# A change to a kernel

A Trainium2 kernel in raw Bass. Each change is traced through the code before it is run; then its result is given, and at the end why.

## The inputs

From the reference program:

~~~python
kernel_name = 'mk_vit_tower_d2_tok_img256_r4_281842'
~~~

The reference program's inputs, by name, type and shape:

~~~text
x: float32 [16, 64, 128, 64]
L0_tok_W: float32 [64, 1152]
L0_attn_qkv_w: float32 [192, 64]
L0_attn_qkv_b: float32 [192]
L0_attn_proj_w: float32 [64, 64]
L0_attn_proj_b: float32 [64]
L0_attn_bias_table: float32 [104]
L0_ffn_route_id: int32 [64]
L0_ffn_Wi: float32 [128, 64]
L0_ffn_bi: float32 [128]
L0_ffn_Wr: float32 [2, 16, 128, 128]
L0_ffn_br: float32 [2, 16, 128]
L0_ffn_Ws: float32 [2, 1, 128, 128]
L0_ffn_bs: float32 [2, 1, 128]
L0_ffn_Wo: float32 [64, 128]
L0_ffn_bo: float32 [64]
L1_attn_qkv_w: float32 [192, 64]
L1_attn_proj_w: float32 [64, 64]
L1_attn_proj_b: float32 [64]
L1_ffn_Wg: float32 [64, 8]
L1_ffn_bg: float32 [8]
L1_ffn_W1: float32 [8, 64, 128]
L1_ffn_b1: float32 [8, 128]
L1_ffn_W2: float32 [8, 128, 64]
L1_ffn_b2: float32 [8, 64]
~~~

## The kernel

This version passes the check below. Parts that the changes do not touch are left out, as marked.

~~~python
from contextlib import ExitStack
import concourse.bass as bass
from concourse import mybir
F32 = mybir.dt.float32
BF16 = mybir.dt.bfloat16
I32 = mybir.dt.int32
ALU = mybir.AluOpType
ACT = mybir.ActivationFunctionType
AX = mybir.AxisListType
B, C, T, V_LEN = 16, 64, 128, 64
N_TOK = 1024
P = 128
JT = N_TOK // P
H, HD = 8, 8
HID = 128
E = 8
G = 4
EPS = 1e-5
PARTS = 3
PROD = PARTS * PARTS * HD
WINDOW = 7
K_MAX = 96
K_NAT = 96
K_ALL = K_MAX + PARTS
UNITS = 16
HEAD_GROUPS = [(0, 1, 2, 3, 4, 5, 6, 7)]
ROWS_H = 0
HEADS = 4
SUPER = 32
SUPERS = 4
N_ACC = SUPERS // 2
LEAD = 14
TURN = 5
RING_USES = SUPER + 1
TILES = 8
ATTN = SUPERS * SUPER
DMA_QK = (PARTS + 1) * PARTS * 16
DMA_MAX = HEADS * 16
N_TILES = 2 * B * ATTN
FAR = 2.0 ** 100
SIDE_BANKS = {
    "TOKA": ((1,), (0,)), "TOKB": ((0,),), "TOKC": ((0,),), "TR": ((0,),), "QK": ((0, 1),), "QV": ((0, 1),),
    "CT": ((0,), (1,)), "OTR": ((0,),), "PROJ": ((0, 1),), "H1": ((0, 1),), "L0": ((0,), (1,)),
    "L1": ((0,), (1,)), "WO": ((0,),), "GATE": ((0, 1),), "MT": ((0,),), "OUT": ((0,),), "FY0": ((1,),),
}
class Lin:
    def __init__(self, k, c):
        self.k, self.c = k, c
    def __add__(self, n):
        return Lin(self.k + n.k, self.c + n.c) if isinstance(n, Lin) else Lin(self.k, self.c + n)
    __radd__ = __add__
    def __sub__(self, n):
        return self + (-n)
    def __mul__(self, n):
        return Lin(self.k * n, self.c * n)
    __rmul__ = __mul__
def side_parts(stages):
    for name, b, *more in stages:
        n = {"RL": 4 * PARTS, "SCR": 1 + PARTS}.get(name, max(len(SIDE_BANKS.get(name, ())), 1))
        for k in range(n):
            yield (name, b, k, k == n - 1, *more)
def buffer_of(a, b):
    if isinstance(b, int):
        if (a, b) == (0, 0):
            return 1
        if (a, b) == (1, B - 1):
            return 0
    return a
def loads_before(a, b):
    if isinstance(b, int):
        if (a, b) == (0, 0):
            return 0
        if (a, b) == (1, B - 1):
            return b
    return b - 1 if a == 0 else b + 1
def tiles_before_free(a, b):
    if a == 0:
        return 0 if isinstance(b, int) and b == 0 else (2 * b - 2) * ATTN
    return 2 * b * ATTN if isinstance(b, int) and b == B - 1 else (2 * b + 1) * ATTN
def side_schedule(r, f1, f2, f3, first=False, last=False):
    at = {n: [] for n in range(2 * ATTN)}
    def put(n, name, b, *more, every=2):
        for k, part in enumerate(side_parts([(name, b, *more)])):
            at[n + every * k].append(part)
    def middle_of(b, n):
        for dn, name, *more in ((0, "CT"), (5, "OTR"), (8, "PROJ", 0), (11, "LN1", "a"),
                                (17, "LN2", "a"), (18, "BO"), (25, "TR", "a"), (28, "H1"), (32, "L0"),
                                (38, "L1"), (44, "WO"), (47, "LN1", "1"), (53, "LN2", "1"),
                                (61, "TR", "1"), (64, "QK", 1), (68, "QV", 1)):
            put(n + dn, name, b, *more)
    def short_middle_of(b, n):
        for dn, name, *more in ((0, "CT"), (4, "OTR"), (6, "PROJ", 0), (8, "LN1", "a"),
                                (12, "LN2", "a"), (12, "BO"), (18, "TR", "a"), (20, "H1"), (22, "L0"),
                                (26, "L1"), (30, "WO"), (32, "LN1", "1"), (36, "LN2", "1"),
                                (42, "TR", "1"), (44, "QK", 1), (46, "QV", 1), (54, "SCR", 1),
                                (54, "VC", 1), (58, "RL", 1)):
            put(n + dn, name, b, *more, every=0 if name in ("SCR", "RL") else 2)
    if first:
        put(0, "ZK", 1)
        short_middle_of(r, 4)
        put(72, "HO0", r + 1)
    else:
        put(2, "SCR", r, 1)
        put(3, "VC", r, 1)
        put(16, "RL", r, 1)
    if f2:
        put(4, "LX", r + 2, 0)
    if f1:
        put(4, "CT", r - 1)
        put(10, "OTR", r - 1)
        put(13, "PROJ", r - 1, 1)
        put(16, "LN1", r - 1, "m")
        put(22, "LN2", r - 1, "m")
        put(30, "TR", r - 1, "m")
        put(33, "GATE", r - 1)
        put(40, "RANK", r - 1)
        put(44, "MT", r - 1)
        put(48, "FW", r - 1)
        for k in range(E + 1):
            put(51 + 3 * k, f"FY{k}", r - 1)
        put(82, "OUT", r - 1)
    if f2:
        put(78, "TOKA", r + 2)
        put(83, "LX", r + 2, 1)
        put(97, "TOKB", r + 2)
        put(102, "TOKC", r + 2)
        put(105, "LN1", r + 2, "0")
        put(111, "LN2", r + 2, "0")
        put(119, "TR", r + 2, "0")
        put(122, "QK", r + 2, 0)
        put(126, "QV", r + 2, 0)
        put(131, "VC", r + 2, 0)
        put(135, "SCR", r + 2, 0)
        put(144, "RL", r + 2, 0)
        put(232, "HO0", r + 2)
    if f3:
        put(96, "WCL", r + 1)
        put(120, "WCA", r + 1)
        if last:
            put(130, "ZK", 0)
            short_middle_of(r + 1, 135)
        else:
            middle_of(r + 1, 133)
    put(150, "HO1", r)
    for parts in at.values():
        banks = [bk for x in parts if x[0] in SIDE_BANKS for bk in SIDE_BANKS[x[0]][x[2]]]
        assert len(banks) == len(set(banks)), parts
    return at
def program_phases():
    start = [("TOKA", 0), ("LX", 0, 1), ("TOKB", 0), ("TOKC", 0), ("LN1", 0, "0"),
             ("LN2", 0, "0"), ("TR", 0, "0"), ("QK", 0, 0), ("QV", 0, 0), ("SCR", 0, 0),
             ("VC", 0, 0), ("RL", 0, 0), ("HO0", 0)]
    first = {n: [] for n in range(ATTN)}
    for n, *stages in ((0, ("LX", 1, 0)), (8, ("TOKA", 1), ("LX", 1, 1)), (16, ("TOKB", 1)),
                       (20, ("TOKC", 1)), (24, ("LN1", 1, "0")), (30, ("LN2", 1, "0")),
                       (38, ("TR", 1, "0")), (44, ("QK", 1, 0), ("WCL", 0)), (50, ("QV", 1, 0)),
                       (54, ("SCR", 1, 0), ("VC", 1, 0)), (62, ("RL", 1, 0)), (80, ("WCA", 0))):
        for k, part in enumerate(side_parts(stages)):
            first[n + 2 * k].append(part)
    ending = side_schedule(B - 1, True, False, False)
    last = {n: [] for n in range(ATTN)}
    end = []
    for n in sorted(ending):
        for x in ending[n]:
            if x[0] in ("SCR", "VC", "RL"):
                continue
            if n < ATTN:
                last[n].append(x)
            else:
                end.append(x)
    f1 = side_schedule(B, True, False, False)
    end += [x for n in sorted(f1) for x in f1[n] if x[0] not in ("SCR", "VC", "RL", "HO1")]
    return [
        ("serial", None, 0, list(side_parts(start))),
        ("first", None, 0, first),
# ... lines 176 to 182 left out
LOOP_FROM, LOOP_TO = 2, B - 2
def side_counts(side, before):
    found, now = {}, dict(before)
    steps = side if isinstance(side, dict) else {0: side}
    for s in sorted(steps):
        for n, (name, _, k, is_last, *_) in enumerate(steps[s]):
            found[s, n] = dict(now)
            if is_last:
                now[name] = now.get(name, 0) + 1
            if name in SIDE_BANKS:
                for bk in SIDE_BANKS[name][k]:
                    now[f"bank{bk}"] = now.get(f"bank{bk}", 0) + 1
    return found, now
NAMES = ["LX", "TOKA", "TOKB", "TOKC", "LN1", "LN2", "TR", "QK", "QV", "SCR", "VC", "RL", "HO0", "HO1",
         "CT", "OTR", "ZK", "PROJ", "BO", "H1", "L0", "L1", "WO", "GATE", "RANK", "MT", "OUT", "WCL", "WCA",
         "bank0", "bank1", "FW"] + [f"FY{k}" for k in range(E + 1)]
def counted_phases():
# ... lines 200 to 224 left out
def before_phase(kind, it):
    if kind == "first":
        return None
    if kind == "last":
        return 1, B - 2
    return (0, 0) if isinstance(it, int) and it == 0 else (1, it - 1)
def tower_kernel(nc, x, w_dft, dft, const, onehot, qk_w, v_w, pw, qk_scale, wi, routed, shared, wo, bo,
                 table, route, wg, w1, b2, w2, out):
    with ExitStack() as ctx:
        def sb(name, shape, dt=F32):
            return ctx.enter_context(nc.sbuf_tensor(name, shape, dt))
        def bank(name):
            return ctx.enter_context(nc.psum_tensor(name, [P, 512], F32))
        def sem(name):
            return ctx.enter_context(nc.semaphore(name))
        QA = [sb(f"q_rows{a}", [K_ALL, H, N_TOK], BF16) for a in (0, 1)]
        KA = [sb(f"k_rows{a}", [K_ALL, H, N_TOK], BF16) for a in (0, 1)]
        VZ = [sb(f"v_padded{a}", [P, JT, H, 32]) for a in (0, 1)]
# ... lines 243 to 245 left out
        mres = sb("max_residue", [P, 2, HEADS, 4])
        mpart = sb("max_parts", [P, 2, HEADS, PARTS, 4], BF16)
        mrow = sb("max_rows", [PARTS * 4 * HEADS, 2, P], BF16)
        acc_sb = sb("acc_sb", [P, N_TOK])
        xt = sb("x_rows", [P, 8, 256])
        xe = sb("x_edge", [P, V_LEN])
# ... lines 252 to 254 left out
        XT = sb("ln_rows", [P, 512])
        Vn = sb("v_natural", [P, JT, 64])
        rec = sb("reciprocals", [P, 2, 4, H])
        OT = sb("attn_or_mask_rows", [P, 512])
        MTf = OT
        WC = sb("group_weights", [P, G, 2, HID + 1])
        WS = sb("shared_weights", [P, 2, HID + 1])
        HE = sb("hidden", [P, E, N_TOK])
        AB, QF = HE[:, 4, :], HE[:, 5, :]
        PT = HE[:, 6:8, :].rearrange("p e n -> p (e n)").bitcast(BF16)[:, 0:PARTS * N_TOK]\
            .rearrange("p (i n) -> p i n", i=PARTS)
        yacc = sb("y_sum", [P, 512])
        gs = sb("gate_scores", [P, JT, E])
# ... lines 268 to 271 left out
        CT = sb("const", [P, P + 200])
# ... lines 273 to 279 left out
        WQK = [sb(f"w_qk{a}", [P, P]) for a in (0, 1)]
        WV = [sb(f"w_v{a}", [P, 64]) for a in (0, 1)]
        WP = [sb(f"w_proj{a}", [P, 64]) for a in (0, 1)]
        scl = sb("qk_scale", [P, 1])
        bqk = [sb(f"b_qk{a}", [P, 1]) for a in (0, 1)]
        bv = [sb(f"b_v{a}", [P, 64]) for a in (0, 1)]
        bp = [sb(f"b_proj{a}", [P, 64]) for a in (0, 1)]
        bi = sb("b_in", [P, 1])
        bg = sb("b_gate", [P, E])
        b1 = sb("b_1", [P, E])
        MS = sb("mask_far", [P, E, HID], BF16)
        WI = sb("w_in", [P, HID])
        WO = sb("w_out", [P, 64])
        bob = sb("b_out", [P, 64])
        WG = sb("w_gate", [P, E])
        W1 = sb("w_1", [P, E, HID])
        W2 = sb("w_2", [P, E, 64])
        B2 = sb("b_2", [P, 64])
        dftc = sb("dft", [18, 16])
        T3 = sb("bias_table", [WINDOW, WINDOW])
        routes = sb("routes", [1, B * G], I32)
        scr = [nc.dram_tensor(f"q_scratch{a}", (PARTS, 64, N_TOK), BF16, kind="Internal").ap()
               for a in (0, 1)]
        scr_k = [nc.dram_tensor(f"k_scratch{a}", (H, PARTS, HD, N_TOK), BF16, kind="Internal").ap()
                 for a in (0, 1)]
        NAT = [bank("nat0"), bank("nat1"), bank("nat2")]
        ST = [bank("st0"), bank("st1")]
        ACC = bank("acc")
        SIDE = [bank("side0"), bank("side1")]
        s_dft = sem("dft_in")
        s_dma, s_dve, s_pool, s_pe, s_act = (sem(n) for n in
                                             ("set_dma", "set_dve", "set_pool", "set_pe", "set_act"))
        nat_ready, nat_free, negm_ready = sem("nat_ready"), sem("nat_free"), sem("negm_ready")
        mchain, parts_ready, keys_clear = sem("mchain"), sem("parts_ready"), sem("keys_clear")
        maxrow_in = [sem("maxrow_in0"), sem("maxrow_in1")]
        st_ready, exp_done, pv_done = sem("st_ready"), sem("exp_done"), sem("pv_done")
        acc_free = sem("acc_free")
        side_full = [sem("side_full0"), sem("side_full1")]
        side_free = [sem("side_free0"), sem("side_free1")]
        x_in, x_used, edge_in, ab_ready = sem("x_in"), sem("x_used"), sem("edge_in"), sem("ab_ready")
        h0n_ready, h1n_ready, ho0, ho1 = sem("h0n_ready"), sem("h1n_ready"), sem("ho0"), sem("ho1")
        ln_d, ln_p, xt_ready, xt_used = sem("ln_d"), sem("ln_p"), sem("xt_ready"), sem("xt_used")
        qk_act, split_p, vn_ready, vc_done = sem("qk_act"), sem("split_p"), sem("vn_ready"), sem("vc_done")
        scr_out = sem("scr_out")
        qk_in = [sem("qk_in0"), sem("qk_in1")]
        tail_d, hres, rec_ready = sem("tail_d"), sem("hres"), sem("rec_ready")
        bo_done, hid_ready, wc_in, wc_ready = sem("bo_done"), sem("hid_ready"), sem("wc_in"), sem("wc_ready")
# ... lines 327 to 331 left out
        PHASES = counted_phases()
        block = ctx.enter_context(nc.Block())
        def counter(reg):
            def at(n):
                if isinstance(n, Lin):
                    if n.k:
                        assert n.k * LOOP_FROM + n.c > 0 and n.k > 0, (n.k, n.c)
                        return reg[0] * n.k + n.c
                    n = n.c
                return max(n, 0)
            return at
        def run_phases(eng, reg, body):
            for kind, it, n0, side, found in PHASES:
                if kind == "loop":
                    with eng.Fori(LOOP_FROM, LOOP_TO) as r:
                        reg[0] = r
                        body("pair", it, n0, side, found)
                else:
                    body(kind, it, n0, side, found)
        def over(n, d):
            return Lin(n.k // d, n.c // d) if isinstance(n, Lin) else n // d
        def n_tiles(kind):
            return 2 * ATTN if kind == "pair" else ATTN
        def vc_index(a, b):
            if a == 1:
                return 2 * b + 3 if isinstance(b, Lin) or b < B - 1 else 2 * b + 2
            return 2 * b if isinstance(b, Lin) or b > 0 else 1
        HALVES = (slice(0, 64), slice(64, P))
        ON = sq
        N_SET_DMA = [0]
        SET_DVE, SET_POOL, SET_PE, SET_ACT = 14, 8, 2, 0
        @block.sync
        def _(eng):
            reg = [None]
            at = counter(reg)
            def alone(_):
                eng.sem_inc(sp_passed, 1)
            n_dma = [0]
            def load(dst, src, done=s_dma):
                eng.dma_start(dst, src).then_inc(done, 16)
                n_dma[0] += 16 if done is s_dma else 0
            def load_x(b, half):
                item = x[b if isinstance(b, int) else reg[0] * b.k + b.c]
                for hh in range(2):
                    eng.dma_start(xt[64 * hh:64 * hh + 64, :, :],
                                  item.rearrange("c (m h j) v -> c m h (j v)", h=2, j=4)
                                  [:, 8 * half:8 * half + 8, hh]).then_inc(x_in, 16)
                if half == 0:
                    for hh in range(2):
                        eng.dma_start(xe[64 * hh:64 * hh + 64, :], item[:, T - 1, :]).then_inc(edge_in, 16)
# ... lines 382 to 388 left out
            for c7 in range(WINDOW):
                load(T3[c7:c7 + 1, :], table[WINDOW - 1 - c7:2 * WINDOW - 1 - c7].unsqueeze(0))
            load(scl[:, :], qk_scale)
            twice = (slice(0, 64), slice(64, P))
            for half in twice:
                load(WI[half, :], wi[0:64])
                load(WG[half, :], wg[0:64])
                load(W1[half, :, :], w1[0:64])
                for a in (0, 1):
                    load(WQK[a][half, :], qk_w[a, 0:64])
                    load(WV[a][half, :], v_w[a, 0:64])
                    for c in range(HEADS):
                        for g in range(2):
                            row, head = half.start + HD * (2 * c + g), HD * (HEADS * g + c)
                            load(WP[a][row:row + HD, :], pw[a, head:head + HD])
            load(WO[:, :], wo)
            load(bob[:, :], bo.unsqueeze(0).to_broadcast([P, 64]))
            load(WS[:, :, :], shared)
            load(W2[:, :, :], w2)
            load(bi[:, :], wi[64].unsqueeze(1))
            load(bg[:, :], wg[64:65].to_broadcast([P, E]))
            for e in range(E):
                load(b1[:, e:e + 1], w1[64, e].unsqueeze(1))
            for a in (0, 1):
                load(bqk[a][:, :], qk_w[a, 64].unsqueeze(1))
                load(bv[a][:, :], v_w[a, 64:65].to_broadcast([P, 64]))
                load(bp[a][:, :], pw[a, 64:65].to_broadcast([P, 64]))
            load(routes[:, :], route.unsqueeze(0))
            N_SET_DMA[0] = n_dma[0]
            eng.wait_ge(s_dve, SET_DVE)
# ... lines 419 to 422 left out
            for a in (1, 0):
                for s in range(PARTS):
                    row = PROD + WINDOW * s
                    load(QA[a][row:row + WINDOW, :, :],
                         hot[0:WINDOW, :].unsqueeze(1).to_broadcast([WINDOW, H, N_TOK]))
                    load(KA[a][row:row + WINDOW, :, :],
                         PT[0:WINDOW, s, :].unsqueeze(1).to_broadcast([WINDOW, H, N_TOK]))
            N_SET_DMA.append(n_dma[0])
            eng.wait_ge(s_dma, n_dma[0])
            def max_dma(kind, it, n0, q, last=False):
                a, b, g, half = super_of(kind, it, q)
                v0 = over(n0, SUPER)
                turn = RING_USES * (v0 + q + 1) + (0 if last else TURN)
                alone(eng.wait_ge(nat_free, at(turn + 1)))
                for hh in range(HEADS):
                    eng.dma_start(QA[buffer_of(a, b)][K_MAX:K_ALL, HEADS * g + hh, half * 512:half * 512 + 512],
                                  mrow[4 * PARTS * hh:4 * PARTS * hh + 4 * PARTS, q % 2, :])\
                        .then_inc(maxrow_in[q % 2], 16)
            def side_stage(stage, n, tile=0):
                name, b, k, _, *more = stage
                if name in ("RL", "SCR") and tile:
                    alone(eng.wait_ge(st_ready, tile))
                if name == "LX":
                    half = more[0]
                    alone(eng.wait_ge(x_used, at(2 * b + half)))
                    load_x(b, half)
                elif name == "SCR":
                    u = buffer_of(more[0], b)
                    if k == 0:
                        alone(eng.wait_ge(split_p, at(4 * (n["SCR"] + 1))))
                        alone(eng.wait_ge(qk_in[u], at(DMA_QK * loads_before(more[0], b))))
                        eng.dma_start(scr[u].rearrange("i p n -> p i n"), PT[0:64, :, :]).then_inc(scr_out, 16)
                    else:
                        eng.dma_start(scr_k[u][:, k - 1], PT[64:P, k - 1, :]).then_inc(scr_out, 16)
                elif name == "RL":
                    a = more[0]
                    u = buffer_of(a, b)
                    if k == 0:
                        alone(eng.wait_ge(scr_out, at(16 * (1 + PARTS) * (n["RL"] + 1))))
                        alone(eng.wait_ge(st_ready, at(tiles_before_free(a, b))))
                        if a == 1 and b in (0, B - 1):
                            alone(eng.wait_ge(keys_clear, 1 if b == 0 else 2))
                    i, j = k // (PARTS + 1), k % (PARTS + 1)
                    if j < PARTS:
                        row = PARTS * HD * i + HD * j
                        eng.dma_start(QA[u][row:row + HD, :, :],
                                      scr[u][i, 0:64, :].rearrange("(h d) n -> d h n", d=HD))\
                            .then_inc(qk_in[u], 16)
                    else:
                        eng.dma_start(KA[u][PARTS * HD * i:PARTS * HD * (i + 1), :, :],
                                      scr_k[u].rearrange("h j d n -> (j d) h n")).then_inc(qk_in[u], 16)
                elif name == "WCL":
                    alone(eng.wait_ge(hid_ready, at(6 * b)))
                    for g in range(G):
                        idx = b * G + g if isinstance(b, int) else reg[0] * (b.k * G) + (b.c * G + g)
                        e = eng.value_load(routes[0:1, bass.ds(idx, 1)], min_val=0, max_val=15)
                        eng.dma_start(WC[:, g, :, :], routed[bass.ds(e, 1)].squeeze(0)).then_inc(wc_in, 16)
                elif name == "OUT":
                    item = b if isinstance(b, int) else reg[0] * b.k + b.c
                    alone(eng.wait_ge(out_ready, at(b + 1)))
                    eng.dma_start(out[item].rearrange("(p j) d -> p j d", j=JT), ot[:, :, :])\
                        .then_inc(out_dma, 16)
            def body(kind, it, n0, side, found):
                if kind == "serial":
                    for k, stage in enumerate(side):
                        side_stage(stage, found[0, k])
                    return
                if kind == "first":
                    max_dma(kind, it, n0, 0)
# ... lines 492 to 502 left out
        def _(eng):
# ... lines 504 to 520 left out
            def side_bank(n, k, use=0, passed=None):
                eng.wait_ge(side_free[k], at(n[f"bank{k}"] + use))
                if passed is not None:
                    eng.sem_inc(passed, 1)
                return SIDE[k]
            def natural(n, rows, w, cols):
                both = side_bank(n, 0), side_bank(n, 1)
                for j in range(4):
                    for par, half in enumerate(HALVES):
                        mm = eng.matmul(both[par][:, j * cols:j * cols + cols], rows[half, j * P:j * P + P],
                                        w[half, :], start=(j == 0), stop=True, skip_group_check=True)
                        if j == 3:
                            mm.then_inc(side_full[par], 1)
            def tok_block(n, dst, cols, rhs):
                for j in range(4):
                    mm = eng.matmul(dst[:, 0:cols], Wf[:, j, :, :].rearrange("p a o -> p (a o)"), rhs(j),
                                    start=(j == 0), stop=(j == 3))
                return mm
            def side_stage(stage, n, tile, slot):
# ... lines 540 to 560 left out
                elif name == "TR":
# ... lines 562 to 567 left out
                    mm.then_inc(side_full[0], 1)
                elif name == "QK":
                    eng.wait_ge(xt_ready, at(n["TR"]))
                    both = side_bank(n, 0), side_bank(n, 1)
# ... lines 572 to 664 left out
            def turn(n0, q, last=False):
                place = 0 if last else TURN
                v = over(n0, SUPER) + q
                eng.wait_ge(parts_ready, at(v))
                eng.wait_ge(nat_free, at(RING_USES * v + place - len(NAT) + 1))
                eng.matmul(NAT[place % len(NAT)][0:PARTS * 4 * HEADS, 0:P],
                           mpart[:, (q - 1) % 2, :, :, :].rearrange("p h i q -> p (h i q)"),
                           ident_b[:, :], start=True, stop=True).then_inc(nat_ready, 1)
            def nat(kind, it, n0, m):
                q, j = m // SUPER, m % SUPER
                a, b, g, half = super_of(kind, it, q)
                u = buffer_of(a, b)
                if q % SUPERS == 0 and j == 0:
                    eng.wait_ge(qk_in[u], at(DMA_QK * (loads_before(a, b) + 1)))
                place = j + (j >= TURN)
                eng.wait_ge(nat_free, at(RING_USES * (over(n0, SUPER) + q) + place - len(NAT) + 1))
                h, c, kh = HEADS * g + j // 8, half * 512 + j % 8 // 2 * P, j % 2
                eng.matmul(NAT[place % len(NAT)][:, :], QA[u][0:K_NAT, h, c:c + P],
                           KA[u][0:K_NAT, h, kh * 512:kh * 512 + 512], start=True, stop=True)\
                    .then_inc(nat_ready, 1)
            def hidden_out(side, found, n, back):
                for name, b, *_ in side.get(n, ()):
                    if name == "FW":
                        eng.wait_ge(he_ready, at(2 * E * (b + 1) - back))
            def scores(kind, it, n0, n, side, found):
# ... lines 690 to 697 left out
                t, h = i // HEADS, HEADS * g + i % HEADS
                eng.matmul(ST[n % 2][:, :], KA[u][0:K_ALL, h, t * P:t * P + P],
                           QA[u][0:K_ALL, h, half * 512:half * 512 + 512], start=True, stop=True)\
                    .then_inc(st_ready, 1)
            def pv(a, b, g, n0, first_tile):
# ... lines 703 to 750 left out
        def _(eng):
# ... lines 752 to 756 left out
            def full(n, k, use=0):
                eng.wait_ge(side_full[k], at(n[f"bank{k}"] + use + 1))
                return SIDE[k]
            by_patch = AB[:, :].rearrange("p (j v n) -> p j v n", j=JT, n=2)
            def by_parity(tile, par):
                return tile.rearrange("p (j a q) -> p a j q", j=4, a=2)[:, par]
            def half_patches(bk, half):
                v = bk[:, :].rearrange("p (m v) -> p m v", m=8)
                eng.activation(by_patch[0:64, :, :, half], v[0:64], ACT.Copy)
                if half == 1:
                    eng.activation(by_patch[64:P, JT - 1, :, 0], v[64:P, 0, :], ACT.Copy)
                return eng.activation(by_patch[64:P, 0:JT - 1, :, half], v[64:P, 1:8, :], ACT.Copy)
            def side_stage(stage, n):
# ... lines 770 to 788 left out
                elif name == "TR":
# ... lines 790 to 793 left out
                    eng.sem_inc(xt_ready, 1)
                elif name == "QK":
                    eng.wait_ge(split_p, at(4 * n["QK"]))
                    eng.wait_ge(y_ready, at(n["FY8"]))
                    for par in range(2):
# ... lines 799 to 828 left out
                            if ll == 0 else \
                            HE[:, 0, :].rearrange("p (j g q) -> p j g q", j=JT, g=G)[:, :, g, :]
                        ins = eng.activation(dst, bk[:, c:c + 256].rearrange("p (j q) -> p j q", j=JT),
                                             ACT.Relu, bias=WC[:, g, ll, HID:HID + 1])
                    ins.then_inc(side_free[k], 1)
                    eng.wait_ge(side_free[k], at(n[f"bank{k}"] + 1))
                    eng.sem_inc(hid_ready, 1)
                elif name == "MT":
                    eng.wait_ge(hres, at(n["PROJ"]))
                    bk = full(n, 0)
                    eng.activation(MTf[:, :], bk[:, :], ACT.Copy)
                    eng.activation(MTb[:, :], bk[:, :], ACT.Copy).then_inc(side_free[0], 1)
                    eng.wait_ge(side_free[0], at(n["bank0"] + 1))
                    eng.sem_inc(mt_ready, 1)
            def hidden(b, n, slot):
                eng.wait_ge(h1n_ready, at(n["WO"]))
                eng.wait_ge(y_ready, at(b))
                eng.wait_ge(h0n_ready, at(n["TOKC"]))
                eng.wait_ge(scr_out, at(16 * (1 + PARTS) * n["QK"]))
                for e in range(E):
                    both = SIDE if e % 2 == 0 else (ST[slot % 2], ST[(slot + 1) % 2])
                    for par in range(2):
                        eng.wait_ge(fw_ready, at(2 * E * b + 2 * e + par + 1))
                        eng.activation(HE[:, e, par * 512:par * 512 + 512], both[par][:, :], ACT.Gelu,
                                       bias=b1[:, e:e + 1]).then_inc(he_ready, 1)
                eng.wait_ge(he_ready, at(2 * E * (b + 1)))
                eng.sem_inc(xt_used, 1)
            def acc_out(half, n0, q):
                if q % SUPERS == 1:
                    eng.wait_ge(tail_d, at(2 * (over(n0, ATTN) + q // SUPERS)))
                eng.wait_ge(pv_done, at(over(n0 + SUPER * (q + 1), HEADS)))
                eng.activation(acc_sb[:, half * 512:half * 512 + 512], ACC[:, :], ACT.Copy)\
                    .then_inc(acc_free, 1)
            def body(kind, it, n0, side, found):
                if kind == "serial":
                    for k, stage in enumerate(side):
                        if stage[0] == "FW":
# ... lines 866 to 888 left out
        def _(eng):
# ... lines 890 to 892 left out
            def step(ins):
                ins.then_inc(s_dve, 1)
                done[0] += 1
                eng.wait_ge(s_dve, done[0])
            for tile in (QA[0], KA[0]):
                ins = eng.memset(tile[64:K_ALL, :, :], 0.0)
            step(ins)
            step(eng.memset(KA[0][K_MAX:K_ALL, :, :], 1.0))
            eng.wait_ge(s_dma, N_SET_DMA[0])
            eng.wait_ge(s_pe, 2)
# ... lines 903 to 918 left out
            for half in HALVES:
                for e in range(E):
                    at_e = slice(half.start, half.start + E)
                    ins = eng.tensor_scalar(MS[at_e, e, :],
                                            ident[at_e, half.start + e:half.start + e + 1].to_broadcast([E, HID]),
                                            FAR, None, ALU.mult)
            step(ins)
# ... lines 926 to 929 left out
            step(ins)
            step(eng.tensor_copy(PT[0:WINDOW, 0, :], biasf))
            step(eng.tensor_tensor(biasf, biasf, PT[0:WINDOW, 0, :], ALU.subtract))
            step(eng.tensor_copy(PT[0:WINDOW, 1, :], biasf))
            step(eng.tensor_tensor(PT[0:WINDOW, 2, :], biasf, PT[0:WINDOW, 1, :], ALU.subtract))
            for ll in range(2):
                ins = eng.tensor_tensor(WS[:, ll, 0:HID], WS[:, ll, 0:HID], ident, ALU.add)
# ... lines 937 to 941 left out
            def full(n, k, use=0):
                eng.wait_ge(side_full[k], at(n[f"bank{k}"] + use + 1))
                return SIDE[k]
            def nat3(bk):
                return bk[:, :].rearrange("p (j c) -> p j c", j=JT)
            def nat4(bk, cols):
                return bk[:, 0:4 * cols].rearrange("p (j c) -> p j c", j=4)
            def passed_both(n):
                for par in range(2):
                    eng.wait_ge(side_free[par], at(n[f"bank{par}"] + 1))
            def side_stage(stage, n):
                name, b, k, is_last, *more = stage
                if name == "ZK":
                    eng.wait_ge(st_ready, ATTN if b == 1 else ATTN * (2 * B - 2))
                    eng.memset(KA[b][64:K_MAX, :, :], 0.0).then_inc(keys_clear, 1)
                elif name == "TOKC":
                    eng.wait_ge(ho0, at(b))
# ... lines 959 to 976 left out
                elif name == "QV":
                    eng.wait_ge(vc_done, at(n["QV"]))
                    for par in range(2):
                        bk = full(n, par)
                        eng.tensor_tensor(Vn[:, par::2, :], nat4(bk, 64),
                                          bv[more[0]][:, :].unsqueeze(1).to_broadcast([P, 4, 64]), ALU.add)\
                            .then_inc(side_free[par], 1)
                    passed_both(n)
                    eng.sem_inc(vn_ready, 1)
                    eng.sem_inc(xt_used, 1)
                elif name == "CT":
                    bk = full(n, k)
                    eng.wait_ge(hres, at(n["CT"]))
                    heads = bk[:, :].rearrange("p (j h d) -> p j h d", j=4, d=16)
                    eng.reciprocal(rec[:, k, :, :], heads[:, :, :, HD:HD + 1].rearrange("p j h o -> p j (h o)"))\
                        .then_inc(rec_ready, 1)
                    eng.wait_ge(rec_ready, at(2 * n["CT"] + k + 1))
                    eng.tensor_tensor(ON[:, 4 * k:4 * k + 4, :].rearrange("p j (h d) -> p j h d", d=HD),
                                      heads[:, :, :, 0:HD],
                                      rec[:, k, :, :].unsqueeze(3).to_broadcast([P, 4, H, HD]), ALU.mult)\
                        .then_inc(side_free[k], 1)
                    eng.wait_ge(side_free[k], at(n[f"bank{k}"] + 1))
# ... lines 999 to 1015 left out
                elif name == "GATE":
                    eng.wait_ge(xt_ready, at(n["TR"]))
                    for par in range(2):
                        bk = full(n, par)
                        eng.tensor_tensor(gs[:, par::2, :], nat4(bk, E),
                                          bg[:, :].unsqueeze(1).to_broadcast([P, 4, E]), ALU.add)\
                            .then_inc(side_free[par], 1)
                    passed_both(n)
                    eng.sem_inc(gate_d, 2)
                    other = gs[:, :, :].unsqueeze(2).to_broadcast([P, JT, E, E])
                    own = gs[:, :, :].unsqueeze(3).to_broadcast([P, JT, E, E])
                    for tile, op in ((xc, ALU.is_ge), (sq, ALU.is_gt)):
                        eng.tensor_tensor(tile[:, :, :].rearrange("p j (e f) -> p j e f", e=E),
# ... lines 1029 to 1049 left out
            def rows_out(n0, q, last=False):
                place = 0 if last else TURN
                use = RING_USES * (over(n0, SUPER) + q) + place
                eng.wait_ge(maxrow_in[(q - 1) % 2], at(DMA_MAX * (over(n0, 2 * SUPER) + (q - 1) // 2)))
                eng.wait_ge(nat_ready, at(use + 1))
                eng.tensor_copy(mrow[:, (q - 1) % 2, :], NAT[place % len(NAT)][0:PARTS * 4 * HEADS, 0:P])\
                    .then_inc(nat_free, 1)
            def reduce_tile(n0, m):
                q, j = m // SUPER, m % SUPER
                place = j + (j >= TURN)
                eng.wait_ge(nat_ready, at(RING_USES * (over(n0, SUPER) + q) + place + 1))
                if j == 0:
                    eng.wait_ge(negm_ready, at(over(n0, SUPER) + q - 1))
                eng.tensor_reduce(mx[:, q % 2, j // 8, j % 8 // 2, j % 2:j % 2 + 1], NAT[place % len(NAT)][:, :],
                                  AX.X, ALU.max).then_inc(nat_free, 1)
            def super_max(n0, q):
                v = over(n0, SUPER) + q
                eng.wait_ge(nat_free, at(RING_USES * (v + 1)))
                eng.wait_ge(parts_ready, at(v - 1))
                eng.tensor_reduce(neg_max[:, q % 2, :, :], mx[:, q % 2, :, :, :], AX.X, ALU.max, negate=True)\
                    .then_inc(negm_ready, 1)
            def body(kind, it, n0, side, found):
# ... lines 1072 to 1095 left out
        def _(eng):
            reg = [None]
            at = counter(reg)
            def alone(_):
                eng.sem_inc(pool_passed, 1)
            n_set = [0]
            def clear(ap, value=0.0):
                eng.memset(ap, value).then_inc(s_pool, 1)
                n_set[0] += 1
                eng.wait_ge(s_pool, n_set[0])
            clear(MS[:, :, :])
            clear(QA[1][64:K_ALL, :, :])
            clear(KA[1][64:K_MAX, :, :])
            clear(KA[1][K_MAX:K_ALL, :, :], 1.0)
            for a in (0, 1):
                clear(VZ[a][:, :, :, :])
            clear(B2[:, :])
            for a in (0, 1):
                for g in range(2):
                    ins = eng.memset(VZ[a][:, :, HEADS * g:HEADS * g + HEADS, 16 * g + HD:16 * g + HD + 1], 1.0)
            ins.then_inc(s_pool, 1)
            eng.wait_ge(s_pool, SET_POOL)
            eng.wait_ge(s_dma, N_SET_DMA[1])
            def wide(col):
                return ln_s[:, col, :].unsqueeze(2).to_broadcast([P, JT, 64])
            def side_stage(stage, n):
                name, b, _, is_last, *more = stage
# ... lines 1123 to 1131 left out
                        .then_inc(ln_p, 1)
                    alone(eng.wait_ge(ln_p, at(k6 + 1)))
                    eng.tensor_tensor(xc[:, :, :], src[:, :, :], wide(1), ALU.subtract).then_inc(ln_p, 1)
                    alone(eng.wait_ge(ln_p, at(k6 + 2)))
                    eng.tensor_tensor(sq[:, :, :], xc[:, :, :], xc[:, :, :], ALU.mult).then_inc(ln_p, 1)
                elif name == "LN2":
                    k6 = 6 * n["LN2"]
                    alone(eng.wait_ge(ln_d, at(2 * n["LN2"] + 2)))
                    eng.tensor_scalar(ln_s[:, 3, :], ln_s[:, 2, :], 1.0 / 64, EPS, ALU.mult, ALU.add)\
                        .then_inc(ln_p, 1)
                    alone(eng.wait_ge(ln_p, at(k6 + 4)))
                    eng.tensor_tensor(ln_s[:, 4, :], ln_s[:, 3, :], half_pow, ALU.pow).then_inc(ln_p, 1)
                    alone(eng.wait_ge(ln_p, at(k6 + 5)))
                    eng.tensor_tensor(xc[:, :, :], xc[:, :, :], wide(4), ALU.mult).then_inc(ln_p, 1)
                elif name == "QK":
                    q = n["QK"]
                    for par in range(2):
                        alone(eng.wait_ge(side_free[par], at(n[f"bank{par}"] + 1)))
                    alone(eng.wait_ge(scr_out, at(16 * (1 + PARTS) * q)))
                    eng.tensor_scalar(PT[:, 0, :], QF[:, :], 1.0, 0.0, ALU.mult, ALU.add).then_inc(split_p, 1)
                    alone(eng.wait_ge(split_p, at(4 * q + 1)))
                    eng.tensor_tensor(QF[:, :], QF[:, :], PT[:, 0, :], ALU.subtract).then_inc(split_p, 1)
                    alone(eng.wait_ge(split_p, at(4 * q + 2)))
                    eng.tensor_scalar(PT[:, 1, :], QF[:, :], 1.0, 0.0, ALU.mult, ALU.add).then_inc(split_p, 1)
                    alone(eng.wait_ge(split_p, at(4 * q + 3)))
                    eng.tensor_tensor(PT[:, 2, :], QF[:, :], PT[:, 1, :], ALU.subtract).then_inc(split_p, 1)
                elif name == "VC":
                    a = more[0]
                    alone(eng.wait_ge(vn_ready, at(n["VC"] + 1)))
                    alone(eng.wait_ge(pv_done, at(over(tiles_before_free(a, b), HEADS))))
                    for g in range(2):
                        heads = slice(HEADS * g, HEADS * g + HEADS)
                        ins = eng.tensor_copy(VZ[buffer_of(a, b)][:, :, heads, 16 * g:16 * g + HD],
                                              Vn[:, :, :].rearrange("p j (h d) -> p j h d", d=HD)[:, :, heads, :])
                    ins.then_inc(vc_done, 1)
                elif name == "HO0":
                    alone(eng.wait_ge(h1n_ready, at(b)))
                    alone(eng.wait_ge(h0n_ready, at(b + 1)))
                    eng.tensor_tensor(h0c[:, :, :], h0n[:, :, :],
                                      bp[0][:, :].unsqueeze(1).to_broadcast([P, JT, 64]), ALU.add)\
                        .then_inc(ho0, 1)
                elif name == "HO1":
                    alone(eng.wait_ge(out_ready, at(b)))
                    alone(eng.wait_ge(h1n_ready, at(b + 1)))
                    eng.tensor_tensor(h1c[:, :, :], h1n[:, :, :],
                                      bp[1][:, :].unsqueeze(1).to_broadcast([P, JT, 64]), ALU.add)\
                        .then_inc(ho1, 1)
                elif name == "BO":
                    eng.tensor_tensor(h0c[:, :, :], h0c[:, :, :],
                                      bob[:, :].unsqueeze(1).to_broadcast([P, JT, 64]), ALU.add)\
                        .then_inc(bo_done, 1)
                elif name == "WCA":
                    alone(eng.wait_ge(wc_in, at(16 * G * (b + 1))))
                    for g in range(G):
                        ins = eng.tensor_tensor(WC[:, g, :, :], WC[:, g, :, :], WS[:, :, :], ALU.add)
                    ins.then_inc(wc_ready, 1)
                elif name == "GATE":
                    for m, (tile, tri) in enumerate(((xc, low), (sq, upp))):
                        alone(eng.wait_ge(gate_d, at(6 * b + 3 + m)))
                        eng.tensor_tensor(tile[:, :, :], tile[:, :, :],
                                          tri.unsqueeze(1).to_broadcast([P, JT, 64]), ALU.mult)\
                            .then_inc(gate_p, 1)
                    alone(eng.wait_ge(gate_p, at(3 * b + 2)))
                    eng.tensor_tensor(xc[:, :, :], xc[:, :, :], sq[:, :, :], ALU.add).then_inc(gate_p, 1)
            def split_max(n0, q):
                v = over(n0, SUPER) + q
                alone(eng.wait_ge(negm_ready, at(v + 1)))
                alone(eng.wait_ge(nat_ready, at(RING_USES * (v - 1) + TURN + 1)))
                p, nm, rs = mpart[:, q % 2], neg_max[:, q % 2, :, :], mres[:, q % 2, :, :]
                eng.tensor_scalar(p[:, :, 0, :], nm, 1.0, 0.0, ALU.mult, ALU.add).then_inc(mchain, 1)
                alone(eng.wait_ge(mchain, at(3 * v + 1)))
                eng.tensor_tensor(rs, nm, p[:, :, 0, :], ALU.subtract).then_inc(mchain, 1)
                alone(eng.wait_ge(mchain, at(3 * v + 2)))
                eng.tensor_scalar(p[:, :, 1, :], rs, 1.0, 0.0, ALU.mult, ALU.add).then_inc(mchain, 1)
                alone(eng.wait_ge(mchain, at(3 * v + 3)))
                eng.tensor_tensor(p[:, :, 2, :], rs, p[:, :, 1, :], ALU.subtract).then_inc(parts_ready, 1)
# ... lines 1208 to 1222 left out
def kernel(**inputs):
# ... lines 1224 to 1228 left out
    f = np.float32
    def rows(*parts, n=P):
        m = np.concatenate([np.asarray(p, f).reshape(-1, p.shape[-1]) for p in parts])
        return np.concatenate([m, np.zeros((n - m.shape[0], m.shape[1]), f)])
# ... lines 1233 to 1241 left out
    for g, heads in enumerate(HEAD_GROUPS):
        for pos, h in enumerate(heads):
            for c in range(4):
                for d in range(HD):
                    comb[g, 32 * c + ROWS_H * pos + d, HD * h + d] = 1
                    comb[g, 32 * c + ROWS_H * pos + HD, 64 + HD * h + d] = 1
    e, o = np.arange(E)[:, None], np.arange(E)[None, :]
    low, upp = (o < e).astype(f).ravel(), (o > e).astype(f).ravel()
# ... lines 1250 to 1253 left out
    arrays["const"] = np.concatenate(
        [eye, *comb, np.tile(low, (P, 1)), np.tile(upp, (P, 1)), eye[:, 0:64] + eye[:, 64:128],
         np.full((P, 8), -0.5, f), sel.reshape(P, -1)], axis=1)
    arrays["qk_scale"] = np.concatenate([np.full((64, 1), HD ** -0.5, f), np.ones((64, 1), f)])
    qkv, qkvb, qkv1 = inp["L0_attn_qkv_w"].T, inp["L0_attn_qkv_b"][None, :], inp["L1_attn_qkv_w"].T
    arrays["qk_w"] = np.stack([rows(qkv[:, 0:128], qkvb[:, 0:128]), rows(qkv1[:, 0:128])])
    arrays["v_w"] = np.stack([rows(qkv[:, 128:], qkvb[:, 128:]), rows(qkv1[:, 128:])])
    arrays["pw"] = np.stack([rows(inp[f"L{a}_attn_proj_w"].T, inp[f"L{a}_attn_proj_b"][None, :])
                             for a in (0, 1)])
    arrays["wi"] = rows(inp["L0_ffn_Wi"].T, inp["L0_ffn_bi"][None, :])
    wr = np.concatenate([inp["L0_ffn_Wr"].transpose(1, 3, 0, 2),
                         inp["L0_ffn_br"].transpose(1, 2, 0)[..., None]], axis=3)
# ... lines 1266 to 1271 left out
    arrays["route"] = inp["L0_ffn_route_id"]
    arrays["wg"] = rows(inp["L1_ffn_Wg"], inp["L1_ffn_bg"][None, :])
    w1 = np.concatenate([inp["L1_ffn_W1"].transpose(1, 0, 2), inp["L1_ffn_b1"][None]])
    arrays["w1"] = np.concatenate([w1, np.zeros((P - 65, E, HID), f)])
    arrays["b2"] = rows(inp["L1_ffn_b2"])
    arrays["w2"] = inp["L1_ffn_W2"].transpose(1, 0, 2)
    arrays = {k: np.ascontiguousarray(v) for k, v in arrays.items()}
    nc = _bacc.Bacc("TRN2", target_bir_lowering=False, num_devices=1)
    aps = {k: nc.dram_tensor(f"in_{k}", v.shape, _mybir.dt.from_np(v.dtype), kind="ExternalInput").ap()
           for k, v in arrays.items()}
    result = nc.dram_tensor("out_h", (B, N_TOK, 64), F32, kind="ExternalOutput").ap()
# ... lines 1283 to 1286 left out
~~~

## The check

Each version is built for the chip and then run in the instruction-level simulator with its race detector on. The run must end, and the outputs must be finite and agree with the reference within bounds. A version can fail by a data race, a semaphore race, a deadlock, NaN or inf, wrong values, a read of memory that it has not written, or a refusal by the build. The simulator fills memory that was never written with NaN and refuses most reads of bytes that still belong to an earlier tile.

## Change 1, to the kernel above

~~~diff
--- before.py
+++ after.py
@@ -34,7 +34,7 @@
 RING_USES = SUPER + 1
 TILES = 8
 ATTN = SUPERS * SUPER
-DMA_QK = (PARTS + 1) * PARTS * 16
+DMA_QK = 2 * PARTS * 16
 DMA_MAX = HEADS * 16
 N_TILES = 2 * B * ATTN
 FAR = 2.0 ** 100
@@ -56,7 +56,7 @@
     __rmul__ = __mul__
 def side_parts(stages):
     for name, b, *more in stages:
-        n = {"RL": 4 * PARTS, "SCR": 1 + PARTS}.get(name, max(len(SIDE_BANKS.get(name, ())), 1))
+        n = {"RL": 2 * PARTS, "SCR": 2 * PARTS}.get(name, max(len(SIDE_BANKS.get(name, ())), 1))
         for k in range(n):
             yield (name, b, k, k == n - 1, *more)
 def buffer_of(a, b):
@@ -102,7 +102,7 @@
     else:
         put(2, "SCR", r, 1)
         put(3, "VC", r, 1)
-        put(16, "RL", r, 1)
+        put(16, "RL", r, 1, every=4)
     if f2:
         put(4, "LX", r + 2, 0)
     if f1:
@@ -131,7 +131,7 @@
         put(126, "QV", r + 2, 0)
         put(131, "VC", r + 2, 0)
         put(135, "SCR", r + 2, 0)
-        put(144, "RL", r + 2, 0)
+        put(147, "RL", r + 2, 0, every=4)
         put(232, "HO0", r + 2)
     if f3:
         put(96, "WCL", r + 1)
@@ -154,7 +154,7 @@
     for n, *stages in ((0, ("LX", 1, 0)), (8, ("TOKA", 1), ("LX", 1, 1)), (16, ("TOKB", 1)),
                        (20, ("TOKC", 1)), (24, ("LN1", 1, "0")), (30, ("LN2", 1, "0")),
                        (38, ("TR", 1, "0")), (44, ("QK", 1, 0), ("WCL", 0)), (50, ("QV", 1, 0)),
-                       (54, ("SCR", 1, 0), ("VC", 1, 0)), (62, ("RL", 1, 0)), (80, ("WCA", 0))):
+                       (54, ("SCR", 1, 0), ("VC", 1, 0)), (66, ("RL", 1, 0)), (80, ("WCA", 0))):
         for k, part in enumerate(side_parts(stages)):
             first[n + 2 * k].append(part)
     ending = side_schedule(B - 1, True, False, False)
@@ -298,9 +298,9 @@
         dftc = sb("dft", [18, 16])
         T3 = sb("bias_table", [WINDOW, WINDOW])
         routes = sb("routes", [1, B * G], I32)
-        scr = [nc.dram_tensor(f"q_scratch{a}", (PARTS, 64, N_TOK), BF16, kind="Internal").ap()
+        scr = [nc.dram_tensor(f"q_scratch{a}", (PARTS, HD, H, N_TOK), BF16, kind="Internal").ap()
                for a in (0, 1)]
-        scr_k = [nc.dram_tensor(f"k_scratch{a}", (H, PARTS, HD, N_TOK), BF16, kind="Internal").ap()
+        scr_k = [nc.dram_tensor(f"k_scratch{a}", (PARTS, HD, H, N_TOK), BF16, kind="Internal").ap()
                  for a in (0, 1)]
         NAT = [bank("nat0"), bank("nat1"), bank("nat2")]
         ST = [bank("st0"), bank("st1")]
@@ -451,26 +451,26 @@
                     if k == 0:
                         alone(eng.wait_ge(split_p, at(4 * (n["SCR"] + 1))))
                         alone(eng.wait_ge(qk_in[u], at(DMA_QK * loads_before(more[0], b))))
-                        eng.dma_start(scr[u].rearrange("i p n -> p i n"), PT[0:64, :, :]).then_inc(scr_out, 16)
-                    else:
-                        eng.dma_start(scr_k[u][:, k - 1], PT[64:P, k - 1, :]).then_inc(scr_out, 16)
+                    rows, i = (scr, scr_k)[k // PARTS][u], k % PARTS
+                    eng.dma_start(rows[i].rearrange("d h n -> h d n"), PT[64 * (k // PARTS):64 * (k // PARTS) + 64, i, :])\
+                        .then_inc(scr_out, 16)
                 elif name == "RL":
                     a = more[0]
                     u = buffer_of(a, b)
                     if k == 0:
-                        alone(eng.wait_ge(scr_out, at(16 * (1 + PARTS) * (n["RL"] + 1))))
+                        alone(eng.wait_ge(scr_out, at(16 * 2 * PARTS * (n["RL"] + 1))))
                         alone(eng.wait_ge(st_ready, at(tiles_before_free(a, b))))
                         if a == 1 and b in (0, B - 1):
                             alone(eng.wait_ge(keys_clear, 1 if b == 0 else 2))
-                    i, j = k // (PARTS + 1), k % (PARTS + 1)
-                    if j < PARTS:
-                        row = PARTS * HD * i + HD * j
-                        eng.dma_start(QA[u][row:row + HD, :, :],
-                                      scr[u][i, 0:64, :].rearrange("(h d) n -> d h n", d=HD))\
-                            .then_inc(qk_in[u], 16)
+                    i = k // 2
+                    rows = slice(PARTS * HD * i, PARTS * HD * (i + 1))
+                    if k % 2 == 0:
+                        eng.dma_start(QA[u][rows, :, :],
+                                      scr[u][i].rearrange("d h n -> d (h n)").unsqueeze(0)
+                                      .to_broadcast([PARTS, HD, H * N_TOK])).then_inc(qk_in[u], 16)
                     else:
-                        eng.dma_start(KA[u][PARTS * HD * i:PARTS * HD * (i + 1), :, :],
-                                      scr_k[u].rearrange("h j d n -> (j d) h n")).then_inc(qk_in[u], 16)
+                        eng.dma_start(KA[u][rows, :, :],
+                                      scr_k[u].rearrange("j d h n -> (j d) (h n)")).then_inc(qk_in[u], 16)
                 elif name == "WCL":
                     alone(eng.wait_ge(hid_ready, at(6 * b)))
                     for g in range(G):
@@ -844,7 +844,7 @@
                 eng.wait_ge(h1n_ready, at(n["WO"]))
                 eng.wait_ge(y_ready, at(b))
                 eng.wait_ge(h0n_ready, at(n["TOKC"]))
-                eng.wait_ge(scr_out, at(16 * (1 + PARTS) * n["QK"]))
+                eng.wait_ge(scr_out, at(16 * 2 * PARTS * n["QK"]))
                 for e in range(E):
                     both = SIDE if e % 2 == 0 else (ST[slot % 2], ST[(slot + 1) % 2])
                     for par in range(2):
@@ -1147,7 +1147,7 @@
                     q = n["QK"]
                     for par in range(2):
                         alone(eng.wait_ge(side_free[par], at(n[f"bank{par}"] + 1)))
-                    alone(eng.wait_ge(scr_out, at(16 * (1 + PARTS) * q)))
+                    alone(eng.wait_ge(scr_out, at(16 * 2 * PARTS * q)))
                     eng.tensor_scalar(PT[:, 0, :], QF[:, :], 1.0, 0.0, ALU.mult, ALU.add).then_inc(split_p, 1)
                     alone(eng.wait_ge(split_p, at(4 * q + 1)))
                     eng.tensor_tensor(QF[:, :], QF[:, :], PT[:, 0, :], ALU.subtract).then_inc(split_p, 1)
~~~

### Trace

1. The hunks, in order.
 - `DMA_QK` goes from 192 to 96 (`qk_in`).
 - `side_parts`: RL goes from 12 parts to 6, SCR from 4 to 6.
 - `put(16, "RL", r, 1)` gains `every=4`.
 - RL for r+2 moves from 144 to 147, with `every=4`.
 - In the first phase RL moves from 62 to 66.
 - Both scratch tensors become `(PARTS, HD, H, N_TOK)` in DRAM.
 - SP's SCR now issues six writes from PT. RL issues three broadcast loads into QA and three loads into KA. The `scr_out` wait in RL becomes 96 per use.
 - `hidden` (ACT) and Pool's QK take the same new multiplier on `scr_out`.

2. `DMA_QK` and the number of increments. RL has parts k = 0..5, each one `dma_start(...).then_inc(qk_in[u], 16)`, so 6 × 16 = 96. The constant is `2 * PARTS * 16` = 96. The readers are `nat`, at `DMA_QK * (loads_before(a, b) + 1)`, and SCR k=0, at `DMA_QK * loads_before`. For (0,0), buffer 1, `nat` waits 96. For (1,0), `loads_before` is 1 and the wait is 192. For (1,15), buffer 0 and 15 earlier loads (b = 1..15 of a = 0), the wait is 1536. Each value is a full total, so a partly landed DMA cannot satisfy it.

3. SCR count. Six parts increment `scr_out` by 16 each, 96 per use. RL waits `16 * 2 * PARTS * (n["RL"] + 1)`: 96 on the first use, 192 on the second, 3072 on the 32nd. `hidden` and Pool's QK multiply 96 by `n["QK"]`. `n` may be a `Lin`; `int * Lin` goes through `__rmul__`. No printed line still uses `16 * (1 + PARTS)` after the diff. The bodies left out may hold others, and those cannot be judged.

4. Can different increments satisfy one of these waits? SP waits the complete `scr_out` total at RL k=0, before it reaches the next item's SCR, so no later SCR increment can fill an earlier RL total. For `qk_in[u]`, the next load of the same buffer is preceded by SCR k=0, which waits for all earlier loads. The DMA notes in the Trainium skill say that only the full count means landed data and that, with two DMAs in flight on one semaphore, a wait for the first one's count can pass before that DMA has fully landed. These waits use totals.

5. Addresses written by SCR. For k=0, `rows, i = (scr, scr_k)[0][u], 0`; the source is `PT[0:64, 0, :]` and the destination `rows[0]` viewed as h d n. PT row 8h+d goes to `rows[0][d, h, :]`. For k=2 it is i=2 of Q. For k=3 the tensor is `scr_k`, i=0, PT[64:128]; for k=5, i=2. All 3 × 64 × 1024 elements of both tensors are written. The removed K write paired an (8, 8, 1024) view of DRAM with a (64, 1024) source, the same form as now, so this shape pairing was already in the built kernel. Partitions are stepped by the leading dim only.

6. Addresses read by RL. At k=0, rows 0:24 of QA[u] take `scr[u][0]` as [3, 8, 8192], so source element (j, d, h·1024+n) lands at row 8j+d, head h, token n. The old code wrote row `24*i + 8*j + d` from `scr[u][i]` row 8h+d. These are the same values. At k=1, KA rows 0:24 take `scr_k` (j, d) flattened: row 8j+d holds part j. The old view gave the same. At k=4 and 5 rows 48:72 are filled, so 72 rows = PROD are covered and rows 72 to 92 keep the bias and one-hot data.

7. Is the broadcast load legal? The destination is (24, 8, 1024) and the source (3, 8, 8192), both 196608 elements of BF16. The row of 8 × 1024 in QA is contiguous, so it folds to [24, 8192] against [3, 8, 8192]. The source has a zero step on the outermost dim; the skill's DMA rules allow a source to repeat. Would the destination need a partition step in a later dim? Its own pattern keeps 24 partitions in dim 0, so the mis-addressing case there does not arise from this line. The engine count falls to 3, which is speed only. Runs of 16 KiB keep descriptors far below 65,535. Whether the builder compares rank and sizes more strictly is not printed. Step 5's pairing shows it accepts unequal shapes of equal size in at least one form, so a small doubt stays.

8. Does `(j d) (h n)` rearrange? `scr_k[u]` is contiguous in j d h n, so both groups merge. `scr[u][i]` is contiguous too.

9. Schedule in a pair. SCR (1, r) takes 2, 4, ..., 12; RL takes 16, 20, ..., 36, whereas before it ended at 38. SCR (0, r+2) takes 135..145 and RL 147, 151, ..., 167, before 144..166. All SCR parts precede RL k=0, as the wait requires on an in-order issuer. Buffer 0 is free after `(2b-2)*ATTN` tiles, which for b = r+2 is (2r+2)·128. The pair begins at tile 256r+128, so that count belongs to position 128. Issue at 147 lies later, so the RL wait can be met. The data is first needed at position 210 of this pair, where `nat`, which runs `SUPER + LEAD` tiles ahead, waits for it.

10. First phase. SCR parts fall at 54..64, VC at 66 since the enumeration continues, and RL at 66..76, all under 128. VC runs on Pool and RL on SP, so sharing step 66 orders nothing wrongly. The next QV in the short middle comes in the following pair, behind this VC on Pool. In the short middle SCR uses `every=0` at n+54 and RL at n+58, and the six parts keep list order. `found` advances SCR and RL only at the last part, so k=0 reads the right count.

11. PT reuse. PT lies in HE[6:8]. The six SCR reads all count into `scr_out`. Pool's next split waits 96·q: after serial and first, q=2 and the wait is 192, both SCRs landed. `hidden` waits before it writes HE. Both writers are held until the two new Q reads have also landed. SCR's start still waits `split_p` at `4 * (n["SCR"] + 1)`.

12. Overwrite of scratch and of QA/KA. SCR k=0 waits for the loads of buffer u that read the scratch. RL k=0 keeps `st_ready` and `keys_clear`, and the later RL parts follow on the same issuer. KA rows 64:72, cleared by ZK, are therefore written after the clear. `max_dma` writes QA rows 96:99, outside 0:72.

13. Weighing. Counts, layouts and order agree in every printed place. The riskiest new access is the broadcast load into `QA[u][rows, :, :]`; its data is covered by the wait for 96 per use on `scr_out`, and its consumer by the `qk_in` wait in `nat`. What remains is a possible shape refusal by the builder, or a use of the old count in a line left out. The forecast is a pass.

Verdict before the run: it passes the check (chance of passing: 84 in 100).

### Result

The version passed the check. It also gave the right result on a Trainium2 chip.

## Why change 1 passed

A near version deadlocked:

~~~text
DeadlockException: Deadlock detected!
simulate(): machine quiescent with 6 timeline(s) still parked — deadlock:
  Core 0: SP waits for an instruction of its own.
  Core 0: SP is stuck at I-274 (EventSemaphore, just before kernel.py:468): scr_out (Sem138) is 176 and must be >= 192. SP I-278 (DMACopy, kernel.py:455) would add 16, but comes 3 instructions after this wait, on the same engine; 180 more instructions would add to it.
  Core 0: ACT is stuck at I-30452 (Activation, kernel.py:876): st_ready (Sem114) is 83 and must be >= 84. PE I-4108 (Matmult, kernel.py:699) would add 1, but comes 2 instructions after I-4105, where PE is stuck; 4012 more instructions would add to it.
[cut]
~~~

From that version to this one:

~~~diff
--- before.py
+++ after.py
@@ -103,5 +103,5 @@
         put(2, "SCR", r, 1)
         put(3, "VC", r, 1)
-        put(16, "RL", r, 1)
+        put(16, "RL", r, 1, every=4)
     if f2:
         put(4, "LX", r + 2, 0)
@@ -132,5 +132,5 @@
         put(131, "VC", r + 2, 0)
         put(135, "SCR", r + 2, 0)
-        put(144, "RL", r + 2, 0)
+        put(147, "RL", r + 2, 0, every=4)
         put(232, "HO0", r + 2)
     if f3:
@@ -155,5 +155,5 @@
                        (20, ("TOKC", 1)), (24, ("LN1", 1, "0")), (30, ("LN2", 1, "0")),
                        (38, ("TR", 1, "0")), (44, ("QK", 1, 0), ("WCL", 0)), (50, ("QV", 1, 0)),
-                       (54, ("SCR", 1, 0), ("VC", 1, 0)), (62, ("RL", 1, 0)), (80, ("WCA", 0))):
+                       (54, ("SCR", 1, 0), ("VC", 1, 0)), (66, ("RL", 1, 0)), (80, ("WCA", 0))):
         for k, part in enumerate(side_parts(stages)):
             first[n + 2 * k].append(part)
~~~

The easiest place to break is the growth of `SCR` from 4 parts to 6. SP waits in program order, so every SCR write that an RL wait counts must be issued before RL part 0. The rule comes from the code and the message.

In the first phase `(54, ("SCR", 1, 0), ("VC", 1, 0))` spreads SCR over 54, 56, ..., 64. The near version kept `(62, ("RL", 1, 0))`, so RL part 0 came after SCR part 4 and before part 5. Its wait needs 16 · 6 · 2 = 192; the serial SCR gave 96 and five parts 80, that is 176. The message shows exactly this: `scr_out` is 176, must be 192, and SP's own I-278 comes 3 instructions later. The ACT wait on `st_ready` (83 of 84), with PE stuck, is likely a consequence.

With `(66, ("RL", 1, 0))` part 5 is issued first. In the pair, `put(135, "SCR", r + 2, 0)` ends at 145, so the old 144 had the same inversion (not run by itself); `put(147, "RL", r + 2, 0, every=4)` closes it. The RL at 16 already follows SCR at 2 to 12, so its `every=4` is only pacing. The short middles keep SCR at n+54 before RL at n+58.

The trace in hindsight. The forecast was right. Steps 9 and 10 decided it: all six SCR parts (135 to 145, and 54 to 64) precede RL at 147 and 66, on an issuer that waits in order. Step 9 names that requirement but does not note that the old starts, 144 and 62, would have broken it.

The pass settles step 7's doubt about the broadcast's shape and step 3's about an old count in an unprinted line. Step 7's acceptance of unequal shapes was an inference from step 5, and step 10's placing of the next QV rests on phase lines left out.

To carry over. When a stage is split into more DMAs that a later wait on the same engine counts, expand both schedules to their positions and check that the last counted DMA is issued before that wait, in every phase.
